# First full raw-semaphore version: cross-attention plus an FP4 feed-forward, pipelined over five engines

A Trainium2 kernel in raw Bass, reviewed for correctness before it was run.

## The reference

~~~python
import numpy as np
import jax
import jax.numpy as jnp
def _softmax(x, axis=-1):
    return jax.nn.softmax(x, axis=axis)
def _gelu(x):
    return jax.nn.gelu(x, approximate=True)
def _silu(x):
    return jax.nn.silu(x)
def _sigmoid(x):
    return jax.nn.sigmoid(x)
def _layernorm(x, axis=-1, eps=1e-05):
    m = jnp.mean(x, axis=axis, keepdims=True)
    v = jnp.var(x, axis=axis, keepdims=True)
    return (x - m) / jnp.sqrt(v + eps)
def _scatter_add(tgt, idx, src, axis=0):
    return tgt.at[idx].add(src)
def _segment_sum(src, seg, n):
    return jax.ops.segment_sum(src, seg, n)
kernel_name = 'mk_xattn_ffn_d1_seqx_r4_d1813f'
def setup_inputs(seed: int=0):
    np.random.seed(seed)
    _w = jnp.asarray
    def _rec_inputs():
        import jax
        import jax.numpy as jnp
        _rk = jax.random.key(seed)
        x = -0.0003929 + 0.9999 * jax.random.normal(jax.random.fold_in(_rk, 1), (16, 512, 256), jnp.float32)
        _lenS = 512 - jax.random.randint(jax.random.fold_in(_rk, 7), (16,), 0, max(1, 512 // 4) + 1, jnp.int32)
        _lenS2 = 64 - jax.random.randint(jax.random.fold_in(_rk, 8), (16,), 0, max(1, 64 // 4) + 1, jnp.int32)
        _ctx_1024P = jax.random.normal(jax.random.fold_in(_rk, 11), (16, 16, 256), jnp.float32)
        _ctx_1024c = jax.random.dirichlet(jax.random.fold_in(_rk, 511), 0.3 * jnp.ones((16,), jnp.float32), (16, 64))
        _ctx_1024t = jnp.einsum('bsk,bkd->bsd', _ctx_1024c, _ctx_1024P)
        _ctx_1024t = _ctx_1024t * jax.lax.rsqrt(jnp.mean(jnp.square(_ctx_1024t)) + 1e-12) * 0.953939
        ctx_1024 = 4.13588e-05 + 0.999923 * (_ctx_1024t + 0.3 * jax.random.normal(jax.random.fold_in(_rk, 611), (16, 64, 256), jnp.float32))
        return (x, ctx_1024)
    x, ctx_1024 = _rec_inputs()
    def _L0_xattn_setup():
        import jax, jax.numpy as jnp
        import numpy as np
        key = jax.random.key(seed)
        k1, k2 = jax.random.split(key)
        B, L, V, D = (8, 512, 256, 256)
        hidden_states = jax.random.normal(k1, (B, L, D), dtype=jnp.float32)
        visual_hidden_state = jax.random.normal(k2, (B, V, D), dtype=jnp.float32)
        return {'hidden_states': hidden_states, 'visual_hidden_state': visual_hidden_state}
    _L0_xattn_all = _L0_xattn_setup()
    _L0_xattn_in = {k: v for k, v in _L0_xattn_all.items() if k in ()}
    del _L0_xattn_all
    def _L0_ffn_setup():
        import jax, jax.numpy as jnp
        import numpy as np
        BLOCK = 16
        _GRID = jnp.array([0.0, 0.5, 1.0, 1.5, 2.0, 3.0, 4.0, 6.0], dtype=jnp.float32)
        _MID = jnp.array([0.25, 0.75, 1.25, 1.75, 2.5, 3.5, 5.0], dtype=jnp.float32)
        def fp4_quant_dequant(x):
            shape = x.shape
            xb = x.reshape(shape[:-1] + (shape[-1] // BLOCK, BLOCK))
            scale = jnp.max(jnp.abs(xb), axis=-1, keepdims=True) / 6.0
            scale = jnp.maximum(scale, jnp.float32(1e-12))
            xn = xb / scale
            idx = jnp.searchsorted(_MID, jnp.abs(xn))
            q = _GRID[idx] * jnp.sign(xn) * scale
            return q.reshape(shape)
        def fp4_linear(x, w):
            xq = fp4_quant_dequant(x)
            wq = fp4_quant_dequant(w)
            return jnp.einsum('bsk,nk->bsn', xq, wq)
        key = jax.random.key(seed)
        k1, k2, k3, k4 = jax.random.split(key, 4)
        H, I = (256, 704)
        x = jax.random.normal(k1, (4, 1024, H), dtype=jnp.float32)
        w_gate = jax.random.normal(k2, (I, H), dtype=jnp.float32) * 0.02
        w_up = jax.random.normal(k3, (I, H), dtype=jnp.float32) * 0.02
        w_down = jax.random.normal(k4, (H, I), dtype=jnp.float32) * 0.02
        return {'x': x, 'w_gate': w_gate, 'w_up': w_up, 'w_down': w_down}
    _L0_ffn_all = _L0_ffn_setup()
    _L0_ffn_in = {k: v for k, v in _L0_ffn_all.items() if k in ('w_gate', 'w_up', 'w_down')}
    del _L0_ffn_all
    return {'x': x, 'ctx_1024': ctx_1024, 'L0_ffn_w_gate': _L0_ffn_in['w_gate'], 'L0_ffn_w_up': _L0_ffn_in['w_up'], 'L0_ffn_w_down': _L0_ffn_in['w_down']}
def reference(x, ctx_1024, L0_ffn_w_gate, L0_ffn_w_up, L0_ffn_w_down):
    import jax
    import jax.numpy as jnp
    def _L0_xattn_ref(hidden_states, visual_hidden_state):
        import jax, jax.numpy as jnp
        import numpy as np
        scores = jnp.einsum('bld,bvd->blv', hidden_states, visual_hidden_state)
        probs = jax.nn.softmax(scores, axis=-1)
        return jnp.einsum('blv,bvd->bld', probs, visual_hidden_state)
    def _L0_ffn_ref(x, w_gate, w_up, w_down):
        import jax, jax.numpy as jnp
        import numpy as np
        BLOCK = 16
        _GRID = jnp.array([0.0, 0.5, 1.0, 1.5, 2.0, 3.0, 4.0, 6.0], dtype=jnp.float32)
        _MID = jnp.array([0.25, 0.75, 1.25, 1.75, 2.5, 3.5, 5.0], dtype=jnp.float32)
        def fp4_quant_dequant(x):
            shape = x.shape
            xb = x.reshape(shape[:-1] + (shape[-1] // BLOCK, BLOCK))
            scale = jnp.max(jnp.abs(xb), axis=-1, keepdims=True) / 6.0
            scale = jnp.maximum(scale, jnp.float32(1e-12))
            xn = xb / scale
            idx = jnp.searchsorted(_MID, jnp.abs(xn))
            q = _GRID[idx] * jnp.sign(xn) * scale
            return q.reshape(shape)
        def fp4_linear(x, w):
            xq = fp4_quant_dequant(x)
            wq = fp4_quant_dequant(w)
            return jnp.einsum('bsk,nk->bsn', xq, wq)
        gate = fp4_linear(x, w_gate)
        y = fp4_linear(x, w_up)
        h = jax.nn.silu(gate) * y
        return fp4_linear(h, w_down)
    x = x + _L0_xattn_ref(_layernorm(x, axis=-1), ctx_1024)
    x = x + _L0_ffn_ref(_layernorm(x, axis=-1), L0_ffn_w_gate, L0_ffn_w_up, L0_ffn_w_down)
    return x
_drawn_inputs = setup_inputs
def setup_inputs(seed=0):
    import zlib
    import numpy as np
    out = dict(_drawn_inputs(seed))
    spreads = {}
    factors = {'L0_ffn_w_gate': 3.139, 'L0_ffn_w_up': 3.081, 'L0_ffn_w_down': 3.069}
    for name, (base, spread) in spreads.items():
        noise = np.random.default_rng([zlib.crc32(name.encode()), seed]).standard_normal(out[name].shape)
        drawn = base * np.exp(spread * noise) if base else spread * noise
        out[name] = jnp.asarray(drawn.astype(out[name].dtype))
    for name, factor in factors.items():
        out[name] = (out[name] * factor).astype(out[name].dtype)
    return out
~~~

## The kernel

A first version; none has passed the check yet.

The kernel computes both residual layers for 16 batches. Fp32 attention for the next batch is interleaved with the feed-forward of the current one, two tiles deep. FP4 rounding is done without comparisons: a magic constant grows with the square of the scaled value, so the fp32 ulp equals the grid step at every magnitude. Quantised operands are scaled by powers of two and split into fp16 high and low parts, so three fp16 matmuls give near-fp32 products. Every cross-engine dependence and, outside PE, every same-engine dependence is carried by a counted semaphore.

~~~python
import concourse.bass as bass
from concourse import mybir
from contextlib import ExitStack
def xattn_fp4_ffn(nc, x, ctx_in, w_gate, w_up, w_down, out):
    fp32, fp16, bf16, i32 = mybir.dt.float32, mybir.dt.float16, mybir.dt.bfloat16, mybir.dt.int32
    ALU, ACT, AX = mybir.AluOpType, mybir.ActivationFunctionType, mybir.AxisListType
    P = 128
    NB, L, D = x.shape
    V = ctx_in.shape[1]
    I = w_gate.shape[0]
    BLK = 16
    TILES = L // P
    NT = NB * TILES
    KD = D // P
    XB, HB = D // BLK, I // BLK
    KI = -(-I // P)
    HALF = I - (KI - 1) * P
    assert HALF == 64 and 2 * I % P == 0
    GU_ROWS = 2 * I // P
    W_GU, W_DN = GU_ROWS * D, KD * I
    W_ALL = W_GU + W_DN
    PIECE = I
    PIECES = W_ALL // PIECE
    EPS, SCALE_MIN = 1e-5, 1e-12
    LAG = 2
    UNROLL = 2 * TILES
    KMAG = float(2 ** 22)
    SQ_SCALE = float((2.0 ** 22 / 6.0) ** 0.5)
    M_BASE = KMAG * 4.0 / 3.0
    X_UP = 1024.0
    W_UP = 8192.0
    POW_MASK, POW_FLIP = 0x7F800000, 0x7F000000
    es = ExitStack()
    with es:
        def sb(name, shape, dt):
            return es.enter_context(nc.sbuf_tensor(name, shape, dt))
        def ps(name, shape):
            return es.enter_context(nc.psum_tensor(name, shape, fp32))
        def sem(name):
            return es.enter_context(nc.semaphore(name))
        gu_ps = ps("gu_ps", [P, 1536])
        hT_ps = ps("hT_ps", [P, 1024])
        y_ps = ps("y_ps", [P, 512])
        a_ps = [ps("a0_ps", [P, 512]), ps("a1_ps", [P, 512])]
        ident = sb("ident", [P, P], fp32)
        neg_half = sb("neg_half", [P, TILES], fp32)
        eps = sb("eps", [P, TILES], fp32)
        w_raw = sb("w_raw", [P, W_ALL], fp32)
        w_y = sb("w_y", [P, W_ALL], fp32)
        w_t = sb("w_t", [P, W_ALL], fp32)
        w_sq = sb("w_sq", [P, W_ALL], bf16)
        w_max = sb("w_max", [P, W_ALL // BLK], fp32)
        w_s = sb("w_s", [P, W_ALL // BLK], fp32)
        w_r = sb("w_r", [P, W_ALL // BLK], fp32)
        w_ns = sb("w_ns", [P, W_ALL // BLK], fp32)
        top = sb("top", [P, 2], fp32)
        top_all = sb("top_all", [P, 2], fp32)
        w_pow = sb("w_pow", [P, 2], fp32)
        w_inv = sb("w_inv", [P, 2], fp32)
        rowsq = sb("rowsq", [P, GU_ROWS], fp32)
        rowtop = sb("rowtop", [P, 1], fp32)
        rowtop_all = sb("rowtop_all", [P, 1], fp32)
        row_pow = sb("row_pow", [P, 1], fp32)
        row_inv = sb("row_inv", [P, 1], fp32)
        gu_down = sb("gu_down", [P, 1], fp32)
        h_min = sb("h_min", [P, 1], fp32)
        h_nrm = sb("h_nrm", [P, 1], fp32)
        y_down = sb("y_down", [P, 1], fp32)
        cst = sb("cst", [P, 4], fp32)
        wT = [sb("wT_hi", [P, KD, 2 * I], fp16), sb("wT_lo", [P, KD, 2 * I], fp16)]
        dT_hi = sb("dT_hi", [P, KI, D], fp16)
        dT_lo = sb("dT_lo", [P, KI, D], fp16)
        x_sb = sb("x_sb", [P, 2, TILES, D], fp32)
        c_sb = sb("c_sb", [2 * V, 2, D], fp32)
        x1 = sb("x1", [P, 2, TILES, D], fp32)
        o_sb = sb("o_sb", [P, 2, TILES, D], fp32)
        bn = sb("bn", [P, TILES, 6], fp32)
        mv = sb("mv", [P, 2, TILES, 2], fp32)
        carrier = sb("carrier", [P, 1], fp32)
        ve = sb("ve", [P, TILES], fp32)
        rstd = sb("rstd", [P, 2, TILES], fp32)
        xn = sb("xn", [P, TILES, D], fp32)
        xnT = sb("xnT", [P, TILES, KD, P], fp32)
        cT = sb("cT", [P, KD, V], fp32)
        s_max = sb("s_max", [P, TILES], fp32)
        s_sub = sb("s_sub", [P, TILES, V], fp32)
        prob = sb("prob", [P, TILES, V], fp32)
        p_sum = sb("p_sum", [P, TILES], fp32)
        p_inv = sb("p_inv", [P, TILES], fp32)
        pT = sb("pT", [2 * V, TILES // 2, P], fp32)
        x_max = sb("x_max", [P, TILES * XB], fp32)
        x_s = sb("x_s", [P, TILES * XB], fp32)
        x_r = sb("x_r", [P, TILES * XB], fp32)
        x_ns = sb("x_ns", [P, TILES * XB], fp32)
        x_y = sb("x_y", [P, TILES * D], fp32)
        x_sq = sb("x_sq", [P, TILES * D], bf16)
        x_t = sb("x_t", [P, TILES * D], fp32)
        xT_hi = sb("xT_hi", [P, 2, TILES, KD, P], fp16)
        xT_lo = sb("xT_lo", [P, 2, TILES, KD, P], fp16)
        sg = sb("sg", [P, 2, I], fp32)
        h_raw = sb("h_raw", [P, 2, I], fp32)
        h_y = sb("h_y", [P, 2, I], fp32)
        h_sq = sb("h_sq", [P, 2, I], bf16)
        h_t = sb("h_t", [P, 2, I], fp32)
        h_max = sb("h_max", [P, 2, HB], fp32)
        h_s = sb("h_s", [P, 2, HB], fp32)
        h_r = sb("h_r", [P, 2, HB], fp32)
        h_ns = sb("h_ns", [P, 2, HB], fp32)
        hT_hi = sb("hT_hi", [P, 2, KI * P], fp16)
        hT_lo = sb("hT_lo", [P, 2, KI * P], fp16)
        w_in = sem("w_in")
        ident_set = sem("ident_set")
        cst_set = sem("cst_set")
        wmax_set = sem("wmax_set")
        top_set = sem("top_set")
        topall_set = sem("topall_set")
        wpow_set = sem("wpow_set")
        ws_set = sem("ws_set")
        wscale_set = sem("wscale_set")
        wy_set = sem("wy_set")
        wsq_set = sem("wsq_set")
        wt_set = sem("wt_set")
        wnq_set = sem("wnq_set")
        wq_set = sem("wq_set")
        rowsq_set = sem("rowsq_set")
        rowtop_set = sem("rowtop_set")
        rowtopall_set = sem("rowtopall_set")
        rowpow_set = sem("rowpow_set")
        hconst_set = sem("hconst_set")
        tail_set = sem("tail_set")
        wTps_set = sem("wTps_set")
        whi_set = sem("whi_set")
        wlo_set = sem("wlo_set")
        x_in = [sem("x_in0"), sem("x_in1")]
        bn1_set = sem("bn1_set")
        mv1_set = sem("mv1_set")
        ve1_set = sem("ve1_set")
        rstd1_set = sem("rstd1_set")
        xn_set = sem("xn_set")
        cTps_set = sem("cTps_set")
        cT_set = sem("cT_set")
        xnTps_set = sem("xnTps_set")
        xnT_set = sem("xnT_set")
        score_set = sem("score_set")
        smax_set = sem("smax_set")
        ssub_set = sem("ssub_set")
        prob_set = sem("prob_set")
        psum_set = sem("psum_set")
        pinv_set = sem("pinv_set")
        pTps_set = sem("pTps_set")
        pT_set = sem("pT_set")
        pv_set = sem("pv_set")
        x1_set = sem("x1_set")
        bn2_set = sem("bn2_set")
        mv2_set = sem("mv2_set")
        ve2_set = sem("ve2_set")
        rstd2_set = sem("rstd2_set")
        xn2_set = sem("xn2_set")
        xmax_set = sem("xmax_set")
        xs_set = sem("xs_set")
        xr_set = sem("xr_set")
        xy_set = sem("xy_set")
        xsq_set = sem("xsq_set")
        xt_set = sem("xt_set")
        xnq_set = sem("xnq_set")
        xq_set = sem("xq_set")
        xTps_set = sem("xTps_set")
        xhi_set = sem("xhi_set")
        xlo_set = sem("xlo_set")
        gate_set = sem("gate_set")
        up_set = sem("up_set")
        sg_set = sem("sg_set")
        h_set = sem("h_set")
        hmax_set = sem("hmax_set")
        hs_set = sem("hs_set")
        hr_set = sem("hr_set")
        hy_set = sem("hy_set")
        hsq_set = sem("hsq_set")
        ht_set = sem("ht_set")
        hnq_set = sem("hnq_set")
        hq_set = sem("hq_set")
        hTps_set = sem("hTps_set")
        hhi_set = sem("hhi_set")
        hlo_set = sem("hlo_set")
        y_set = sem("y_set")
        o_set = sem("o_set")
        o_out = [sem("o_out0"), sem("o_out1")]
        def reach(eng, s, value):
            if not isinstance(value, int) or value > 0:
                eng.wait_ge(s, value)
        def blocks(a):
            return a.rearrange("p (b e) -> p b e", e=BLK)
        def spread(a):
            return a.unsqueeze(2).to_broadcast([a.shape[0], a.shape[1], BLK])
        def weight_groups():
            full = 512
            for k in range(KD):
                for c0 in range(0, 2 * I, full):
                    yield "gu", k, c0, min(full, 2 * I - c0)
            for k in range(0, KI, full // D):
                yield "down", k, 0, full
        class At:
            def __init__(self, i, u):
                self.i, self.u = i, u
            def tiles(self, back):
                return self.i * UNROLL + (self.u - back + 1)
            def batches(self, ahead, each=1, plus=0):
                return self.i * (2 * each) + ((self.u // TILES + ahead + 1) * each + plus)
            def has(self, back):
                return not isinstance(self.i, int) or 0 <= self.i * UNROLL + self.u - back < NT
            def has_batch(self, ahead):
                return not isinstance(self.i, int) or 0 <= self.i * 2 + self.u // TILES + ahead < NB
            def slot(self, back):
                return (self.u - back) % 2
            def tile(self, back):
                return (self.u - back) % TILES
            def half(self, ahead=0):
                return (self.u // TILES + ahead) % 2
        def steps(eng, step):
            for u in range(UNROLL):
                step(At(0, u))
            with eng.Fori(1, NT // UNROLL - 1) as i:
                for u in range(UNROLL):
                    step(At(i, u))
            for u in range(UNROLL + LAG):
                step(At(NT // UNROLL - 1, u))
        FIRST = At(0, -TILES)
        x_v = x.rearrange("b (p j) d -> (b p) (j d)", j=TILES)
        out_v = out.rearrange("b (p j) d -> (b p) (j d)", j=TILES)
        ctx_v = ctx_in.rearrange("b v d -> (b v) d")
        w_gu = w_raw[:, 0:W_GU].rearrange("p (c d) -> p c d", d=D)
        w_dn = w_raw[:, W_GU:W_ALL].rearrange("p (c n) -> p c n", n=I)
        MID = I // P
        block = es.enter_context(nc.Block())
        @block.sync
        def _(sp):
            def load(i, half):
                b = i * 2 + half
                sp.dma_start(x_sb[:, half].rearrange("p j d -> p (j d)"), x_v[bass.ds(b * P, P)]).then_inc(x_in[half], 16)
                for copy in range(2):
                    sp.dma_start(c_sb[copy * V:(copy + 1) * V, half], ctx_v[bass.ds(b * V, V)]).then_inc(x_in[half], 16)
            def store(i, half):
                b = i * 2 + half
                sp.dma_start(out_v[bass.ds(b * P, P)], o_sb[:, half].rearrange("p j d -> p (j d)")).then_inc(o_out[half], 16)
            load(0, 0)
            sp.dma_start(w_gu[:, 0:MID, :], w_gate[0:MID * P].rearrange("(c p) d -> p c d", p=P)).then_inc(w_in, 16)
            sp.dma_start(w_gu[0:HALF, MID, :], w_gate[MID * P:I]).then_inc(w_in, 16)
            sp.dma_start(w_gu[HALF:P, MID, :], w_up[0:P - HALF]).then_inc(w_in, 16)
            sp.dma_start(w_gu[:, MID + 1:GU_ROWS, :], w_up[P - HALF:I].rearrange("(c p) d -> p c d", p=P)).then_inc(w_in, 16)
            sp.dma_start(w_dn, w_down.rearrange("(c p) n -> p c n", p=P)).then_inc(w_in, 16)
            load(0, 1)
            def trade(i, more):
                for half in range(2):
                    if more:
                        sp.wait_ge(x1_set, i * (2 * TILES) + (half + 1) * TILES)
                        load(i + 1, half)
                    sp.wait_ge(o_set, i * (2 * TILES) + (half + 1) * TILES)
                    store(i, half)
            with sp.Fori(0, NB // 2 - 1) as i:
                trade(i, True)
            trade(NB // 2 - 1, False)
            for half in range(2):
                sp.wait_ge(o_out[half], 16 * (NB // 2))
        @block.gpsimd
        def _(pool):
            nc.gpsimd.memset(ident[:], 0.0).then_inc(ident_set, 1)
            pool.wait_ge(ident_set, 1)
            nc.gpsimd.affine_select(out=ident[:], in_=ident[:], compare_op=ALU.not_equal, fill=1.0, base=0,
                                    pattern=[[-1, P]], channel_multiplier=1).then_inc(ident_set, 1)
            nc.gpsimd.memset(neg_half[:], -0.5).then_inc(cst_set, 1)
            nc.gpsimd.memset(eps[:], EPS).then_inc(cst_set, 1)
            def rstd_of(n, at, mv_set, ve_set, rstd_set, used_set):
                pool.wait_ge(mv_set, at.batches(1))
                nc.gpsimd.tensor_tensor(ve[:], mv[:, n, :, 1], eps[:], ALU.add).then_inc(ve_set, 1)
                pool.wait_ge(ve_set, at.batches(1))
                reach(pool, used_set, at.batches(0))
                nc.gpsimd.tensor_tensor(rstd[:, n], ve[:], neg_half[:], ALU.pow).then_inc(rstd_set, 1)
            def x_scaled(at):
                pool.wait_ge(xr_set, at.batches(1))
                reach(pool, xq_set, at.batches(0))
                nc.gpsimd.tensor_tensor(blocks(x_y[:]), blocks(xn[:].rearrange("p j d -> p (j d)")),
                                        spread(x_r[:]), ALU.mult).then_inc(xy_set, 1)
            def x_dequant(at):
                pool.wait_ge(xnq_set, at.batches(1))
                nc.gpsimd.tensor_tensor(blocks(x_t[:]), blocks(x_y[:]), spread(x_ns[:]), ALU.mult).then_inc(xq_set, 1)
            def h_scaled(at):
                s = at.slot(0)
                pool.wait_ge(hr_set, at.tiles(0))
                reach(pool, hq_set, at.tiles(2))
                nc.gpsimd.tensor_tensor(blocks(h_y[:, s]), blocks(h_raw[:, s]), spread(h_r[:, s]), ALU.mult).then_inc(hy_set, 1)
            def h_dequant(at):
                s = at.slot(1)
                pool.wait_ge(hnq_set, at.tiles(1))
                nc.gpsimd.tensor_tensor(blocks(h_t[:, s]), blocks(h_y[:, s]), spread(h_ns[:, s]), ALU.mult).then_inc(hq_set, 1)
            pool.wait_ge(cst_set, 2)
            rstd_of(0, FIRST, mv1_set, ve1_set, rstd1_set, xn_set)
            pool.wait_ge(top_set, 1)
            nc.gpsimd.partition_all_reduce(top_all[:], top[:], P, bass.bass_isa.ReduceOp.max).then_inc(topall_set, 1)
            for k in range(PIECES):
                c = slice(k * PIECE, (k + 1) * PIECE)
                g = slice(k * HB, (k + 1) * HB)
                if k == 0:
                    pool.wait_ge(ws_set, 2)
                nc.gpsimd.tensor_tensor(blocks(w_y[:, c]), blocks(w_raw[:, c]), spread(w_r[:, g]), ALU.mult).then_inc(wy_set, 1)
            rstd_of(1, FIRST, mv2_set, ve2_set, rstd2_set, xn2_set)
            for k in range(PIECES):
                c = slice(k * PIECE, (k + 1) * PIECE)
                g = slice(k * HB, (k + 1) * HB)
                if k == 0:
                    pool.wait_ge(wscale_set, 1)
                if k == PIECES - 1:
                    x_scaled(FIRST)
                pool.wait_ge(wnq_set, k + 1)
                nc.gpsimd.tensor_tensor(blocks(w_raw[:, c]), blocks(w_y[:, c]), spread(w_ns[:, g]), ALU.mult).then_inc(wq_set, 1)
            pool.wait_ge(rowtop_set, 1)
            nc.gpsimd.partition_all_reduce(rowtop_all[:], rowtop[:], P, bass.bass_isa.ReduceOp.max).then_inc(rowtopall_set, 1)
            x_dequant(FIRST)
            def step(at):
                j = at.tile(0)
                ahead = at.has(0) and at.has_batch(1)
                if at.has(1):
                    h_dequant(at)
                if ahead and j == 0:
                    rstd_of(0, at, mv1_set, ve1_set, rstd1_set, xn_set)
                if ahead and j == 2:
                    x_scaled(at)
                if ahead and j == 3:
                    x_dequant(at)
                if at.has(0):
                    h_scaled(at)
                if ahead and j == 1:
                    rstd_of(1, at, mv2_set, ve2_set, rstd2_set, xn2_set)
            steps(pool, step)
        @block.scalar
        def _(act):
            def context_T(at):
                act.wait_ge(cTps_set, at.batches(1))
                reach(act, score_set, at.batches(0))
                nc.scalar.copy(cT[:].rearrange("p k v -> p (k v)"), a_ps[0][:, 0:KD * V]).then_inc(cT_set, 1)
            def xn_T(at):
                for n, c in enumerate((1, 0)):
                    act.wait_ge(xnTps_set, at.batches(1, 2, n - 1))
                    nc.scalar.copy(xnT[:, 2 * c:2 * c + 2].rearrange("p j k t -> p (j k t)"), a_ps[c][:]).then_inc(xnT_set, 1)
            def softmax_exp(at):
                act.wait_ge(ssub_set, at.batches(1))
                reach(act, pTps_set, at.batches(0))
                nc.scalar.activation(prob[:], s_sub[:], ACT.Exp).then_inc(prob_set, 1)
            def prob_T(at):
                act.wait_ge(pTps_set, at.batches(1))
                nc.scalar.copy(pT[:].rearrange("v c t -> v (c t)"), a_ps[1][:, 0:TILES // 2 * P]).then_inc(pT_set, 1)
            def x_square(at):
                act.wait_ge(xy_set, at.batches(1))
                reach(act, xnq_set, at.batches(0))
                nc.scalar.activation(x_sq[:], x_y[:], ACT.Square, scale=SQ_SCALE).then_inc(xsq_set, 1)
            def x_hi(at):
                for c in range(2):
                    act.wait_ge(xTps_set, at.batches(1, 2, c - 1))
                    reach(act, up_set, at.batches(-1, TILES))
                    nc.scalar.copy(xT_hi[:, at.half(1), 2 * c:2 * c + 2].rearrange("p j k t -> p (j k t)"),
                                   a_ps[c][:]).then_inc(xhi_set, 1)
            def h_square(at):
                s = at.slot(1)
                act.wait_ge(hy_set, at.tiles(1))
                reach(act, hnq_set, at.tiles(3))
                nc.scalar.activation(h_sq[:, s], h_y[:, s], ACT.Square, scale=SQ_SCALE).then_inc(hsq_set, 1)
            def gate_silu(at):
                s = at.slot(0)
                act.wait_ge(gate_set, at.tiles(0))
                reach(act, h_set, at.tiles(2))
                nc.scalar.activation(sg[:, s], gu_ps[:, 0:I], ACT.Silu, scale=gu_down[:]).then_inc(sg_set, 1)
            def h_hi(at):
                s = at.slot(2)
                act.wait_ge(hTps_set, at.tiles(2))
                reach(act, y_set, at.tiles(4))
                nc.scalar.copy(hT_hi[:, s], hT_ps[:, 0:KI * P]).then_inc(hhi_set, 1)
            act.wait_ge(tail_set, 1)
            context_T(FIRST)
            xn_T(FIRST)
            softmax_exp(FIRST)
            prob_T(FIRST)
            for k in range(PIECES):
                c = slice(k * PIECE, (k + 1) * PIECE)
                act.wait_ge(wy_set, k + 1)
                nc.scalar.activation(w_sq[:, c], w_y[:, c], ACT.Square, scale=SQ_SCALE).then_inc(wsq_set, 1)
            x_square(FIRST)
            for n, (kind, k, c0, cols) in enumerate(weight_groups()):
                act.wait_ge(wTps_set, n + 1)
                src = a_ps[n % 2][:, 0:cols]
                if kind == "gu":
                    nc.scalar.copy(wT[0][:, k, c0:c0 + cols], src).then_inc(whi_set, 1)
                else:
                    nc.scalar.copy(dT_hi[:, k:k + cols // D].rearrange("p k d -> p (k d)"), src).then_inc(whi_set, 1)
            x_hi(FIRST)
            def step(at):
                j = at.tile(0)
                ahead = at.has(0) and at.has_batch(1)
                if at.has(2):
                    h_hi(at)
                if at.has(1):
                    h_square(at)
                if ahead and j == 1:
                    softmax_exp(at)
                if at.has(0):
                    if at.u == 0 and isinstance(at.i, int) and at.i == 0:
                        act.wait_ge(hconst_set, 1)
                    gate_silu(at)
                if ahead and j == 0:
                    context_T(at)
                    xn_T(at)
                if ahead and j == 1:
                    prob_T(at)
                if ahead and j == 2:
                    x_square(at)
                if ahead and j == 3:
                    x_hi(at)
            steps(act, step)
        @block.vector
        def _(dve):
            V_ = nc.vector
            def stats(at, n, src, bn_set, mv_set, used_set):
                reach(dve, mv_set, at.batches(0))
                for j in range(TILES):
                    V_.bn_stats(bn[:, j], src[:, j]).then_inc(bn_set, 1)
                dve.wait_ge(bn_set, at.batches(1, TILES))
                reach(dve, used_set, at.batches(0, TILES))
                V_.memset(carrier[:], 0.0)
                for j in range(TILES):
                    ins = V_.bn_aggr(mv[:, n, j], bn[:, j])
                ins.then_inc(mv_set, 1)
            def stats1(at):
                half = at.half(1)
                dve.wait_ge(x_in[half], x_count(at))
                if not first(at):
                    dve.wait_ge(mv2_set, at.batches(0))
                stats(at, 0, x_sb[:, half], bn1_set, mv1_set, xn_set)
            def first(at):
                return at is FIRST
            def x_count(at):
                return at.i * 48 + (at.u // TILES + 1) // 2 * 48 + 48
            def normalise(at, n, src, rstd_set, done_set, free_set):
                dve.wait_ge(rstd_set, at.batches(1))
                reach(dve, free_set[0], free_set[1])
                for j in range(TILES):
                    V_.tensor_scalar(xn[:, j], src[:, j], mv[:, n, j, 0:1], rstd[:, n, j:j + 1],
                                     ALU.subtract, ALU.mult).then_inc(done_set, 1)
            def xn1(at):
                normalise(at, 0, x_sb[:, at.half(1)], rstd1_set, xn_set, (xy_set, at.batches(0)))
            def softmax_max(at):
                dve.wait_ge(score_set, at.batches(1))
                score = a_ps[0][:, 0:TILES * V].rearrange("p (j v) -> p j v", v=V)
                V_.tensor_reduce(s_max[:], score, AX.X, ALU.max).then_inc(smax_set, 1)
                dve.wait_ge(smax_set, at.batches(1))
                reach(dve, prob_set, at.batches(0))
                V_.tensor_tensor(s_sub[:], score, s_max[:].unsqueeze(2).to_broadcast([P, TILES, V]),
                                 ALU.subtract).then_inc(ssub_set, 1)
            def softmax_sum(at):
                dve.wait_ge(prob_set, at.batches(1))
                V_.tensor_reduce(p_sum[:], prob[:], AX.X, ALU.add).then_inc(psum_set, 1)
                dve.wait_ge(psum_set, at.batches(1))
                reach(dve, x1_set, at.batches(0, TILES))
                V_.reciprocal(p_inv[:], p_sum[:]).then_inc(pinv_set, 1)
            def residual1(at):
                dve.wait_ge(pinv_set, at.batches(1))
                reach(dve, o_set, at.batches(-1, TILES))
                dve.wait_ge(pv_set, at.batches(1))
                for j in range(TILES):
                    V_.scalar_tensor_tensor(x1[:, at.half(1), j], a_ps[j % 2][:, (j // 2) * D:(j // 2 + 1) * D],
                                            p_inv[:, j:j + 1], x_sb[:, at.half(1), j], ALU.mult, ALU.add).then_inc(x1_set, 1)
            def stats2(at):
                dve.wait_ge(x1_set, at.batches(1, TILES))
                dve.wait_ge(mv1_set, at.batches(1))
                stats(at, 1, x1[:, at.half(1)], bn2_set, mv2_set, xn2_set)
            def xn2_scales(at):
                normalise(at, 1, x1[:, at.half(1)], rstd2_set, xn2_set, (xnTps_set, at.batches(1, 2)))
                dve.wait_ge(xn2_set, at.batches(1, TILES))
                V_.tensor_reduce(x_max[:], blocks(xn[:].rearrange("p j d -> p (j d)")), AX.X, ALU.max,
                                 apply_absolute_value=True).then_inc(xmax_set, 1)
                dve.wait_ge(xmax_set, at.batches(1))
                V_.tensor_scalar(x_s[:], x_max[:], 1.0 / 6.0, SCALE_MIN, ALU.mult, ALU.max).then_inc(xs_set, 1)
                dve.wait_ge(xs_set, at.batches(1))
                reach(dve, xq_set, at.batches(0))
                V_.tensor_scalar(x_ns[:], x_s[:], -X_UP, None, ALU.mult)
                V_.reciprocal(x_r[:], x_s[:]).then_inc(xr_set, 1)
            def x_round(at):
                dve.wait_ge(xsq_set, at.batches(1))
                reach(dve, xTps_set, at.batches(0, 2))
                V_.scalar_tensor_tensor(x_t[:], x_sq[:], M_BASE, x_y[:], ALU.add, ALU.add).then_inc(xt_set, 1)
                dve.wait_ge(xt_set, at.batches(1))
                V_.scalar_tensor_tensor(x_y[:], x_sq[:], M_BASE, x_t[:], ALU.add, ALU.subtract).then_inc(xnq_set, 1)
            def x_lo(at):
                for c in range(2):
                    dve.wait_ge(xhi_set, at.batches(1, 2, c - 1))
                    d = (slice(None), at.half(1), slice(2 * c, 2 * c + 2))
                    V_.tensor_tensor(xT_lo[d].rearrange("p j k t -> p (j k t)"), a_ps[c][:],
                                     xT_hi[d].rearrange("p j k t -> p (j k t)"), ALU.subtract).then_inc(xlo_set, 1)
            def h_product(at):
                s = at.slot(0)
                dve.wait_ge(sg_set, at.tiles(0))
                dve.wait_ge(up_set, at.tiles(0))
                reach(dve, hy_set, at.tiles(2))
                V_.tensor_tensor(h_raw[:, s], gu_ps[:, I:2 * I], sg[:, s], ALU.mult).then_inc(h_set, 1)
            def h_scales(at):
                s = at.slot(0)
                dve.wait_ge(h_set, at.tiles(0))
                V_.tensor_reduce(h_max[:, s], blocks(h_raw[:, s]), AX.X, ALU.max, apply_absolute_value=True).then_inc(hmax_set, 1)
                dve.wait_ge(hmax_set, at.tiles(0))
                V_.tensor_scalar(h_s[:, s], h_max[:, s], 1.0 / 6.0, h_min[:], ALU.mult, ALU.max).then_inc(hs_set, 1)
                dve.wait_ge(hs_set, at.tiles(0))
                reach(dve, hq_set, at.tiles(2))
                V_.tensor_scalar(h_ns[:, s], h_s[:, s], h_nrm[:], None, ALU.mult)
                V_.reciprocal(h_r[:, s], h_s[:, s]).then_inc(hr_set, 1)
            def h_round(at):
                s = at.slot(1)
                dve.wait_ge(hsq_set, at.tiles(1))
                reach(dve, hTps_set, at.tiles(3))
                V_.scalar_tensor_tensor(h_t[:, s], h_sq[:, s], M_BASE, h_y[:, s], ALU.add, ALU.add).then_inc(ht_set, 1)
                dve.wait_ge(ht_set, at.tiles(1))
                V_.scalar_tensor_tensor(h_y[:, s], h_sq[:, s], M_BASE, h_t[:, s], ALU.add, ALU.subtract).then_inc(hnq_set, 1)
            def h_lo(at):
                s = at.slot(2)
                dve.wait_ge(hhi_set, at.tiles(2))
                reach(dve, y_set, at.tiles(4))
                V_.tensor_tensor(hT_lo[:, s], hT_ps[:, 0:KI * P], hT_hi[:, s], ALU.subtract).then_inc(hlo_set, 1)
            def residual2(at):
                j = at.tile(2)
                half = at.half(0) if at.tile(0) >= LAG else at.half(-1)
                dve.wait_ge(y_set, at.tiles(2))
                if j == 0:
                    stored = at.i * 16 + ((at.u - LAG) // TILES) // 2 * 16
                    reach(dve, o_out[half], stored)
                V_.scalar_tensor_tensor(o_sb[:, half, j], y_ps[:, 0:D], y_down[:], x1[:, half, j],
                                        ALU.mult, ALU.add).then_inc(o_set, 1)
            V_.memset(hT_ps[HALF:P, (KI - 1) * P:KI * P], 0.0).then_inc(tail_set, 1)
            stats1(FIRST)
            dve.wait_ge(w_in, 16 * 5)
            V_.tensor_reduce(w_max[:], blocks(w_raw[:]), AX.X, ALU.max, apply_absolute_value=True).then_inc(wmax_set, 1)
            dve.wait_ge(wmax_set, 1)
            NG = W_GU // BLK
            V_.tensor_reduce(top[:, 0:1], w_max[:, 0:NG], AX.X, ALU.max)
            V_.tensor_reduce(top[:, 1:2], w_max[:, NG:], AX.X, ALU.max).then_inc(top_set, 1)
            V_.tensor_scalar(w_s[:], w_max[:], 1.0 / 6.0, SCALE_MIN, ALU.mult, ALU.max).then_inc(ws_set, 1)
            dve.wait_ge(ws_set, 1)
            V_.reciprocal(w_y[:, 0:W_ALL // BLK], w_s[:]).then_inc(wmax_set, 1)
            dve.wait_ge(wmax_set, 2)
            V_.tensor_scalar(w_r[:], w_y[:, 0:W_ALL // BLK], 1.0 - 2.0 ** -23, None, ALU.mult).then_inc(ws_set, 1)
            xn1(FIRST)
            dve.wait_ge(topall_set, 1)
            V_.tensor_scalar(cst[:, 0:2], top_all[:], 2.0 ** -60, None, ALU.max).then_inc(wpow_set, 1)
            dve.wait_ge(wpow_set, 1)
            V_.tensor_scalar(w_pow[:].bitcast(i32), cst[:, 0:2].bitcast(i32), POW_MASK, None, ALU.bitwise_and).then_inc(wpow_set, 1)
            dve.wait_ge(wpow_set, 2)
            V_.tensor_scalar(w_inv[:].bitcast(i32), w_pow[:].bitcast(i32), -1.0, float(POW_FLIP), ALU.mult, ALU.add).then_inc(wpow_set, 1)
            dve.wait_ge(wpow_set, 3)
            V_.tensor_scalar(cst[:, 2:4], w_inv[:], -W_UP, None, ALU.mult).then_inc(wpow_set, 1)
            dve.wait_ge(wpow_set, 4)
            V_.tensor_scalar(w_ns[:, 0:NG], w_s[:, 0:NG], cst[:, 2:3], None, ALU.mult)
            V_.tensor_scalar(w_ns[:, NG:], w_s[:, NG:], cst[:, 3:4], None, ALU.mult).then_inc(wscale_set, 1)
            softmax_max(FIRST)
            softmax_sum(FIRST)
            residual1(FIRST)
            stats2(FIRST)
            for k in range(PIECES):
                c = slice(k * PIECE, (k + 1) * PIECE)
                dve.wait_ge(wsq_set, k + 1)
                V_.scalar_tensor_tensor(w_t[:, c], w_sq[:, c], M_BASE, w_y[:, c], ALU.add, ALU.add).then_inc(wt_set, 1)
                dve.wait_ge(wt_set, k + 1)
                V_.scalar_tensor_tensor(w_y[:, c], w_sq[:, c], M_BASE, w_t[:, c], ALU.add, ALU.subtract).then_inc(wnq_set, 1)
                if k == 1:
                    xn2_scales(FIRST)
            dve.wait_ge(wq_set, PIECES)
            V_.tensor_tensor(w_t[:, 0:W_GU], w_raw[:, 0:W_GU], w_raw[:, 0:W_GU], ALU.mult).then_inc(rowsq_set, 1)
            dve.wait_ge(rowsq_set, 1)
            V_.tensor_reduce(rowsq[:], w_t[:, 0:W_GU].rearrange("p (c d) -> p c d", d=D), AX.X, ALU.add).then_inc(rowsq_set, 1)
            dve.wait_ge(rowsq_set, 2)
            V_.tensor_reduce(rowtop[:], rowsq[:], AX.X, ALU.max).then_inc(rowtop_set, 1)
            for n, (kind, k, c0, cols) in enumerate(weight_groups()):
                dve.wait_ge(whi_set, n + 1)
                src = a_ps[n % 2][:, 0:cols]
                if kind == "gu":
                    V_.tensor_tensor(wT[1][:, k, c0:c0 + cols], src, wT[0][:, k, c0:c0 + cols], ALU.subtract).then_inc(wlo_set, 1)
                else:
                    V_.tensor_tensor(dT_lo[:, k:k + cols // D].rearrange("p k d -> p (k d)"), src,
                                     dT_hi[:, k:k + cols // D].rearrange("p k d -> p (k d)"), ALU.subtract).then_inc(wlo_set, 1)
            x_round(FIRST)
            dve.wait_ge(rowtopall_set, 1)
            V_.tensor_scalar(rowtop[:], rowtop_all[:], 2.0 ** -60, None, ALU.max).then_inc(rowpow_set, 1)
            dve.wait_ge(rowpow_set, 1)
            V_.tensor_scalar(row_pow[:].bitcast(i32), rowtop[:].bitcast(i32), POW_MASK, None, ALU.bitwise_and).then_inc(rowpow_set, 1)
            dve.wait_ge(rowpow_set, 2)
            V_.tensor_scalar(row_inv[:].bitcast(i32), row_pow[:].bitcast(i32), -1.0, float(POW_FLIP), ALU.mult, ALU.add).then_inc(rowpow_set, 1)
            dve.wait_ge(rowpow_set, 3)
            V_.tensor_scalar(gu_down[:], w_pow[:, 0:1], 1.0 / (X_UP * W_UP), None, ALU.mult)
            V_.tensor_scalar(h_min[:], w_inv[:, 0:1], SCALE_MIN * X_UP * W_UP, None, ALU.mult)
            V_.tensor_scalar(h_nrm[:], row_inv[:], w_inv[:, 0:1], -(2.0 ** 14) * W_UP / (1024 * X_UP), ALU.mult, ALU.mult)
            V_.tensor_scalar(cst[:, 0:1], row_pow[:], w_pow[:, 0:1], (1024 * X_UP) / (2.0 ** 14 * W_UP), ALU.mult, ALU.mult)
            V_.tensor_scalar(cst[:, 1:2], w_pow[:, 1:2], w_pow[:, 0:1], 1.0 / (X_UP * W_UP * W_UP), ALU.mult, ALU.mult).then_inc(rowpow_set, 1)
            dve.wait_ge(rowpow_set, 4)
            V_.tensor_tensor(y_down[:], cst[:, 0:1], cst[:, 1:2], ALU.mult).then_inc(hconst_set, 1)
            dve.wait_ge(hconst_set, 1)
            x_lo(FIRST)
            def step(at):
                j = at.tile(0)
                ahead = at.has(0) and at.has_batch(1)
                if at.has(2):
                    h_lo(at)
                if at.has(1):
                    h_round(at)
                if ahead and j == 0:
                    stats1(at)
                if ahead and j == 1:
                    softmax_max(at)
                if ahead and j == 2:
                    xn2_scales(at)
                if ahead and j == 3:
                    x_round(at)
                if at.has(0):
                    h_product(at)
                    h_scales(at)
                if ahead and j == 0:
                    xn1(at)
                if at.has(2):
                    residual2(at)
                if ahead and j == 1:
                    softmax_sum(at)
                    residual1(at)
                    stats2(at)
                if ahead and j == 3:
                    x_lo(at)
            steps(dve, step)
        @block.tensor
        def _(pe):
            T_ = nc.tensor
            def xn_context_T(at):
                half = at.half(1)
                pe.wait_ge(xn_set, at.batches(1, TILES))
                pe.wait_ge(x_in[half], at.i * 48 + (at.u // TILES + 1) // 2 * 48 + 48)
                reach(pe, xlo_set, at.batches(0, 2))
                for c in (1, 0):
                    if c == 0:
                        for k in range(KD):
                            ins = T_.transpose(a_ps[0][:, k * V:(k + 1) * V], c_sb[0:V, half, k * P:(k + 1) * P], ident[0:V, 0:V])
                        ins.then_inc(cTps_set, 1)
                        pe.wait_ge(cT_set, at.batches(1))
                    for j in (0, 1):
                        for k in range(KD):
                            ins = T_.transpose(a_ps[c][:, (j * KD + k) * P:(j * KD + k + 1) * P],
                                               xn[:, 2 * c + j, k * P:(k + 1) * P], ident[:])
                    ins.then_inc(xnTps_set, 1)
            def scores(at):
                pe.wait_ge(xnT_set, at.batches(1, 2))
                for j in range(TILES):
                    for k in range(KD):
                        ins = T_.matmul(a_ps[0][:, j * V:(j + 1) * V], xnT[:, j, k], cT[:, k], start=k == 0, stop=k == KD - 1)
                ins.then_inc(score_set, 1)
            def prob_T(at):
                pe.wait_ge(prob_set, at.batches(1))
                for c in range(TILES // 2):
                    pair = prob[:, 2 * c:2 * c + 2].rearrange("p j v -> p (j v)")
                    ins = T_.transpose(a_ps[1][:, c * P:(c + 1) * P], pair, ident[:])
                ins.then_inc(pTps_set, 1)
            def prob_context(at):
                pe.wait_ge(pT_set, at.batches(1))
                for j in range(TILES):
                    rows = slice((j % 2) * V, (j % 2 + 1) * V)
                    ins = T_.matmul(a_ps[j % 2][:, (j // 2) * D:(j // 2 + 1) * D], pT[rows, j // 2], c_sb[rows, at.half(1)],
                                    start=True, stop=True)
                ins.then_inc(pv_set, 1)
            def x_T(at):
                pe.wait_ge(xq_set, at.batches(1))
                for c in range(2):
                    for j in range(2):
                        for k in range(KD):
                            o = ((2 * c + j) * KD + k) * P
                            ins = T_.transpose(a_ps[c][:, (j * KD + k) * P:(j * KD + k + 1) * P], x_t[:, o:o + P], ident[:])
                    ins.then_inc(xTps_set, 1)
            def gate_up(at):
                j, half = at.tile(0), at.half(0)
                if j == 0:
                    pe.wait_ge(xlo_set, at.batches(0, 2))
                reach(pe, h_set, at.tiles(1))
                for c0 in range(0, 2 * I, 512):
                    c1 = min(c0 + 512, 2 * I)
                    n = 0
                    for k in range(KD):
                        for xs, w in ((xT_hi, 0), (xT_hi, 1), (xT_lo, 0)):
                            ins = T_.matmul(gu_ps[:, c0:c1], xs[:, half, j, k], wT[w][:, k, c0:c1],
                                            start=n == 0, stop=n == 3 * KD - 1)
                            n += 1
                    if c0 < I <= c1:
                        ins.then_inc(gate_set, 1)
                ins.then_inc(up_set, 1)
            def h_T(at):
                s = at.slot(2)
                pe.wait_ge(hq_set, at.tiles(2))
                reach(pe, hlo_set, at.tiles(3))
                for k in range(KI - 1):
                    T_.transpose(hT_ps[:, k * P:(k + 1) * P], h_t[:, s, k * P:(k + 1) * P], ident[:])
                T_.transpose(hT_ps[0:HALF, (KI - 1) * P:KI * P], h_t[:, s, (KI - 1) * P:I], ident[:]).then_inc(hTps_set, 1)
            def down(at):
                s = at.slot(2)
                pe.wait_ge(hlo_set, at.tiles(2))
                reach(pe, o_set, at.tiles(3))
                for k in range(KI):
                    rows = P if k < KI - 1 else HALF
                    hi, lo = hT_hi[0:rows, s, k * P:(k + 1) * P], hT_lo[0:rows, s, k * P:(k + 1) * P]
                    T_.matmul(y_ps[:, 0:D], hi, dT_hi[0:rows, k], start=k == 0, stop=False)
                    T_.matmul(y_ps[:, 0:D], hi, dT_lo[0:rows, k], start=False, stop=False)
                    ins = T_.matmul(y_ps[:, 0:D], lo, dT_hi[0:rows, k], start=False, stop=k == KI - 1)
                ins.then_inc(y_set, 1)
            def weights_T():
                n = 0
                for kind, k, c0, cols in weight_groups():
                    if kind == "gu":
                        if n == 0:
                            pe.wait_ge(wq_set, PIECES)
                    if n >= 2:
                        pe.wait_ge(wlo_set, n - 1)
                    for o in range(0, cols, P):
                        dst = a_ps[n % 2][:, o:o + P]
                        if kind == "gu":
                            src = w_gu[:, (c0 + o) // P, k * P:(k + 1) * P]
                        else:
                            kk, m = k + o // D, (o % D) // P
                            src = w_dn[:, m, kk * P:min((kk + 1) * P, I)]
                            dst = dst[0:src.shape[1]]
                        ins = T_.transpose(dst, src, ident[:])
                    ins.then_inc(wTps_set, 1)
                    n += 1
                pe.wait_ge(wlo_set, n)
            pe.wait_ge(ident_set, 2)
            xn_context_T(FIRST)
            scores(FIRST)
            prob_T(FIRST)
            prob_context(FIRST)
            pe.wait_ge(x1_set, TILES)
            weights_T()
            x_T(FIRST)
            def step(at):
                j = at.tile(0)
                ahead = at.has(0) and at.has_batch(1)
                if at.has(2):
                    h_T(at)
                if at.has(0):
                    gate_up(at)
                if ahead and j == 0:
                    xn_context_T(at)
                if ahead and j == 1:
                    prob_T(at)
                if ahead and j == 3:
                    x_T(at)
                if at.has(2):
                    down(at)
                if ahead and j == 0:
                    scores(at)
                if ahead and j == 1:
                    prob_context(at)
            steps(pe, step)
_INS = ['x', 'ctx_1024', 'L0_ffn_w_gate', 'L0_ffn_w_up', 'L0_ffn_w_down']
_OUTS = [((16, 512, 256), 'float32')]
def kernel(**inputs):
    import numpy as _np
    import concourse.bacc as _bacc
    from concourse import mybir as _mybir
    from concourse.bass_utils import run_bass_kernel_spmd as _run
    nc = _bacc.Bacc("TRN2", target_bir_lowering=False, num_devices=1)
    arrays, args = {}, []
    for name in _INS:
        a = _np.ascontiguousarray(inputs[name])
        arrays[f"in_{name}_dram"] = a
        args.append(nc.dram_tensor(f"in_{name}_dram", a.shape, _mybir.dt.from_np(a.dtype), kind="ExternalInput").ap())
    for i, (shape, dtype) in enumerate(_OUTS):
        dt = _mybir.dt.from_np(_np.dtype(dtype))
        args.append(nc.dram_tensor(f"out_{i}_dram", shape, dt, kind="ExternalOutput").ap())
    xattn_fp4_ffn(nc, *args)
    r = _run(nc, [arrays], core_ids=[0])
    got = tuple(r.results[0][f"out_{i}_dram"] for i in range(len(_OUTS)))
    return got[0]
~~~

## The check

The check is the build for the chip, then a run in the instruction-level simulator with its race detector on. The run must end, and the outputs must be finite and agree with the reference within bounds. The ways it can end:

A. it passes
B. a data race: two accesses to the same memory (SBUF, PSUM or DRAM) that nothing orders, a PSUM bank conflict among them
C. a semaphore race: a wait that different increments can meet, or an increment or clear that is not ordered with a wait and can change what the wait sees
D. deadlock or hang: instructions wait on each other for ever, whether the build finds the cycle, the simulator stops, or the run times out
E. NaN or inf turns up in an output or on the way
F. wrong values: finite, but they differ from the reference by more than the check allows
G. a read of memory that was never written or still holds another tile's data, or an access out of bounds
H. the build refuses the kernel: no space, an operand or instruction that the hardware rules do not allow, or a check of the builder such as low-precision accumulation
I. the chip stops the program with an error

## The review, before the run

**Space.** PSUM is 3+2+1+1+1 = 8 banks. SBUF is roughly 150 KiB per partition. 79 semaphores are used. All three fit.

**a_ps banks (most reused).**
- The order per batch is xn/context transposes, scores, prob transpose, PV, then x_T.
- Transposes start after `reach(pe, xlo_set, at.batches(0, 2))`. Context columns are released by `cT_set`, and scores wait for `xnT_set`.
- PV waits for `pT_set`, which follows `prob_set` and `ssub_set`, so DVE has finished reading the scores.
- x_T waits for `xq_set`, which descends from `x1_set`.
- In the weight phase, group n waits for `wlo_set` n-1, which releases group n-2 in the same bank. The first two groups are covered by `pe.wait_ge(x1_set, TILES)`.

**gu_ps.** `gate_set` fires after columns 512–1023. ACT then reads banks 0–1 while PE fills bank 2. DVE needs both `sg_set` and `up_set`, and the next tile waits for `h_set`. There is no bank that two engines touch at the same time.

**hT_ps tail.** Partitions 64–127 of columns 640–767 are zeroed once, and `tail_set` gates ACT. Transposes touch only partitions 0–63 there, so the full-width copies read written bytes. In the last down group (n=8), the stale upper half was filled by n=6, and matmuls use only rows 0–63.

**Counts.**
- `x_in`: each load adds 48. At i=7, u=0 the wait is 384, and eight loads give 384.
- `o_out`: eight stores reach 128 per half. `stored` at u=2 and u=6 is 16·i, the number of earlier stores of that half.
- Slot reuse of h_raw, h_y, h_t, h_sq and hT at distances 2–4 matches `tiles(2)`, `tiles(3)` and `tiles(4)`.
- The drain trips u=8,9 handle only tiles 62 and 63, with half 1.

**Least trusted wait.** `rstd_of` uses `reach(pool, used_set, at.batches(0))`, but `xn_set` rises by four per batch. Alone it would permit overwriting `rstd` early. It is closed elsewhere: Pool first waits for `mv_set`, and DVE runs `reach(dve, used_set, at.batches(0, TILES))` before the `bn_aggr` that raises it.

**Same-engine hazards.** DVE read-after-write pairs have waits (`bn_set`, `xs_set`, `hs_set`, `xt_set`, `rowpow_set`). `bn` and `carrier` are reused only after `mv1_set` or `mv2_set`. `h_s` reuse is covered through `hy_set`. `x_ns` and `h_ns` rely on in-order completion before the following reciprocal's increment.

**Deadlock.** In the prologue, Pool's second `rstd_of` needs attention, which needs of Pool only what it issues earlier, the first `rstd_of` and `topall_set` among them. `x_scaled(FIRST)` at piece 5 needs `xn2_scales` at piece 1. In the j=0, 1 and 3 steps, PE blocks before `down` only on work that DVE, ACT and Pool issue earlier than their wait for it. SP loads are issued before the step that needs them.

**Rounding.** M starts at 4/3·2^22, reaches 2^23 at |y|=2 and 2^24 at |y|=4, so the ulps are 0.5, 1 and 2. The bf16 square switches grids at about 1.999 and 3.998, where both grids round to the same point. M stays thousands away from the binade edge, so adding y cannot cross it. The second pass yields -q, cancelled by the negative `x_ns`, `w_ns` and `h_ns`.

**Scaling.** Weights stay below 16384 and x near 5·1024. The row-norm bound keeps h near 8192 at worst, all inside fp16. The exponent flip uses multiples of 2^23, exact in fp32. `y_down` undoes both scales. A few values at quantisation boundaries may flip; the effect is local.

**Layout.** Token p·4+j maps identically on load and store. The gate/up seam at chunk 5 matches column 704. The duplicated context at partitions 64–127 aligns with `pT[rows]`.

**Residual doubt.** Builder acceptance of Pool `pow`, `Silu`, the positional reduce arguments and register-valued waits cannot be confirmed from this code. In-order completion inside DVE is also assumed.

Chances: A 0.73, B 0.06, C 0.02, D 0.03, E 0.01, F 0.06, G 0.02, H 0.06, I 0.01.

Forecast: A

## The result

The version passed the check.

## Why

The only evidence shown is the pass itself. There is no earlier try and no run with a part left out, so the reasons below come from the code, and every slip named is not run.

**Attention banks.** `a0_ps` and `a1_ps` serve every stage of the look-ahead batch. Each reuse waits for the last reader:
- New transposes wait on `reach(pe, xlo_set, at.batches(0, 2))`.
- Token transposes into the context's bank wait on `pe.wait_ge(cT_set, at.batches(1))`.
- The prob–context product waits on `pT_set`, which descends from `ssub_set`.

In `scores`, the four groups in one bank run one after another on disjoint columns. A later `start` therefore never meets an open sum there.

**Row tiles.** `prob_context` uses `rows = slice((j % 2) * V, (j % 2 + 1) * V)` and writes `a_ps[j % 2]`. The same parity picks the row half and the bank. The Trainium skill's page "PSUM — Partial Sum Buffer" says that different row tiles writing one bank and quadrant collide. Choosing the bank with `j // 2` would have put both halves in one bank.

**x1 and DVE order.** At u=5 of the first trip, `residual1` runs `reach(dve, o_set, at.batches(-1, TILES))`, which is a wait for 4. The fourth `o_set` increment comes from `residual2` in that same step, for tile 5−2=3. In code order the holder `residual2(at)` stands first and the waiter `residual1(at)` after it, so the wait is met. Swapping the two would make DVE wait for its own later increment.

**rstd and mv.** Pool's `reach(pool, used_set, at.batches(0))` counts batches, while `xn_set` and `xn2_set` rise by four per batch, so that wait is too weak alone. A guard with the full count is on DVE: `reach(dve, used_set, at.batches(0, TILES))` precedes the `bn_aggr` that raises `mv_set`, and Pool waits for `mv_set` first. Without the DVE line, other waits would still order the pair before the next batch's `bn_aggr`: `softmax_max` waits for `score_set`, which descends from PE's wait for all four `xn_set` increments, and `xn2_scales` itself waits for all four `xn2_set` increments.

**gu_ps.** `gate_set` fires after the chunk of columns 512–1023. ACT then reads banks 0–1 while PE fills bank 2. DVE waits for `sg_set` and `up_set`, and the next tile waits for `h_set`.

**DMA counts.** Each load adds 48 to its half's semaphore. At i=7, u=0 the wait is 7·48+48=384, which is exactly eight loads. A reload waits for `x1_set`, so the next load's increments cannot fill an earlier wait.

**Partial tail.** `V_.memset(hT_ps[HALF:P, (KI - 1) * P:KI * P], 0.0)` fills the 64 rows that the last transpose never writes. Without it, ACT's full-height copy would read unwritten PSUM. `down` uses only `HALF` rows there.

**Rounding.** M is 2^22·(4/3 + y²/6), which is 2^23 at y=2 and 2^24 at y=4. The fp32 ulp is then 0.5, 1 and 2, as the grid asks. The bf16 square moves the switches to about 1.999 and 3.998, where both grids give the same point. Both passes use the stored square, so M cancels exactly. With `M_BASE = KMAG` the first switch would move to √6≈2.45, and 2.3 would round to 2.5, which is off the grid.

**Range.** Scaled weights stay below 16384. The row-norm factor bounds h near 8192, so the fp16 pairs do not overflow.

**Not settled.** The pass does not show how close the error came to the bound, how many values sit on another grid point than the reference, or whether the order of unmarked DVE writes (`x_ns`, `h_ns`, the first three `bn_aggr`) is needed in practice.

## On a chip

The Trainium skill's page "ScalarE: Activation LUTs" measures Exp up to 165 ULP off on the chip; nothing shown says whether the simulator reproduces this, and a small difference near an FP4 midpoint becomes a whole grid step. The code lets `x_ns`, `h_ns` and the first three `bn_aggr` results ride on a later DVE instruction's increment, and `down` ends with 64-row matmuls into a bank that full-height ones have just written; nothing shown tests either on a chip.

## The review in hindsight

The forecast was right. The step worth copying was to follow the weakest wait to a guard that holds. The review saw that `xn_set` rises by four while Pool waits in batches, and closed the gap with DVE's `reach(dve, used_set, at.batches(0, TILES))` ahead of `bn_aggr`. It also put numbers on the DMA counts and on the binade switches instead of trusting the constants.

Three gaps are real, though harmless here. "SBUF is roughly 150 KiB per partition" is low: adding up the `sb(...)` lines gives about 168 KiB, still inside the usable 208.

The deadlock paragraph did not work out one tight wait. That is `residual1` on `o_set`, met only because `residual2` stands before it in the same DVE step.

The bank paragraph never asked whether the two row halves in `prob_context` share a bank. The parity in `a_ps[j % 2]` answers that.

## What to carry to other kernels

When a wait's count looks too small for its semaphore, find the other wait that truly orders the pair before calling it a race or calling it safe. In a software pipeline with an engine on both sides of a semaphore, compare the code order of the increment and the wait within one step, because a swap of two calls can deadlock. When matmuls of one tiling mode use different row halves of the array, check that the two halves do not write one PSUM bank and quadrant with nothing that orders them. For rounding by a magic constant, compute where the constant crosses each power of two, and check that both passes use the same stored value.
